# A change to a kernel

A Trainium2 kernel in raw Bass. Each change is traced through the code before it is run; then its result is given, and at the end why.

## The inputs

The reference program's inputs, by name, type and shape:

~~~text
L0_attn_x: float32 [16, 512, 256]
L0_attn_time_mix_k: float32 [1, 1, 256]
L0_attn_time_mix_v: float32 [1, 1, 256]
L0_attn_time_mix_r: float32 [1, 1, 256]
L0_attn_time_decay: float32 [16, 16]
L0_attn_time_first: float32 [16, 16]
L0_attn_Wk: float32 [256, 256]
L0_attn_Wv: float32 [256, 256]
L0_attn_Wr: float32 [256, 256]
L0_attn_Wo: float32 [256, 256]
L0_attn_ln_g: float32 [256]
L0_attn_ln_b: float32 [256]
L0_ffn_gate_weight: float32 [8, 256]
L0_ffn_w_gate: float32 [8, 128, 256]
L0_ffn_w_up: float32 [8, 128, 256]
L0_ffn_w_down: float32 [8, 256, 128]
L0_ffn_ws_gate: float32 [256, 256]
L0_ffn_ws_up: float32 [256, 256]
L0_ffn_ws_down: float32 [256, 256]
~~~

## The kernel

This version passes the check below. Parts that the changes do not touch are left out, as marked.

~~~python
from contextlib import ExitStack
import concourse.bass as bass
from concourse import mybir
F32 = mybir.dt.float32
F16 = mybir.dt.float16
U32 = mybir.dt.uint32
I32 = mybir.dt.int32
ALU = mybir.AluOpType
ACT = mybir.ActivationFunctionType
AX = mybir.AxisListType
P = 128
EPS = 1e-5
TOPK = 2
ROUTE_SCALE = 2.5
W_SCALE = 256.0
W_UNSCALE = 1.0 / W_SCALE
NSEQ, T, C = 16, 512, 256
NE, NSH = 8, 2
NCH = NSH + NE
KC, NT = C // P, T // P
GU = 2 * KC * P
CW = GU + C
GROUPS = 4
PER = NSEQ // GROUPS
BLOCKS = PER * T * TOPK // P + NE
QUADS = BLOCKS // 4
assert BLOCKS % 4 == 0
REGION = PER * T + P
X_ROWS = NE * REGION + P
Y_ROWS = BLOCKS * P
MIX_K, MIX_V, MIX_R, DECAY, FIRST, LN_G, LN_B = range(7)
N_ROWS, N_XT, N_XQ, N_Y, N_HID, N_XC = 3, 2, 3, 2, 2, 2
N_BANKS, N_OUT = 6, 2
HALVES = 2
GATE_0, UP_0, GATE_1, UP_1, DOWN = range(5)
SPLITS = ((0, NSH), (NSH, NSH + 4), (NSH + 4, NCH))
def group_of(s):
    return s // PER
class Plan:
    BEHIND = {"top2": "weights", "choose": "places", "route_exp": "weights"}
    def __init__(self):
        self.tasks, self.after, self.urgency, self.begun, self.not_before = {}, {}, {}, {}, {}
        self.engines = {e: [] for e in ("pe", "act", "dve", "pool", "sp")}
    def add(self, engine, name, key, us, urgency, after=(), lag=0.1, not_before=0.0):
        self.tasks[name, key] = engine, us, lag
        self.not_before[name, key] = not_before
        self.after[name, key] = [a for a in after if a is not None]
        self.urgency[name, key] = urgency
    def run(self, takes, frees, follows):
        n_free = {"bank": N_BANKS, "out": N_OUT, "xt": N_XT, "xq": N_XQ, "rows": N_ROWS, "hid": N_HID, "y": N_Y,
                  "norm": 1, "got0": 1, "got1": 1}
        free = {kind: [(-1.0, b, None) for b in range(n)] for kind, n in n_free.items()}
        has, had = {}, {}
        order = {e: [] for e in self.engines}
        line = {}
        turn = {}
        over, busy = {}, {e: 0.0 for e in order}
        left = {k: len(a) for k, a in self.after.items()}
        users = {}
        for k, a in self.after.items():
            for b in a:
                users.setdefault(b, []).append(k)
        ready = {e: [] for e in order}
        for k, n in left.items():
            if n == 0:
                ready[self.tasks[k][0]].append(k)
        events = [(at, None) for at in {0.0, *self.not_before.values()}]
        now, pair = 0.0, None
        while events:
            events.sort(key=lambda e: e[0])
            now = events[0][0]
            while events and events[0][0] <= now:
                _, k = events.pop(0)
                if k is None:
                    continue
                over[k] = now
                for taker, kind, b in frees(k):
                    free[kind].append((now, has[taker, kind][b], (taker, b)))
                for u in users.get(k, ()):
                    left[u] -= 1
                    if left[u] == 0:
                        ready[self.tasks[u][0]].append(u)
            for e in order:
                if busy[e] > now:
                    continue
                best = None
                for k in ready[e]:
                    if self.not_before[k] > now:
                        continue
                    stream = follows(k)
                    if stream and stream[1] is not None:
                        if stream[1] not in turn.get(stream[0], {}):
                            continue
                        n = turn[stream[0]][stream[1]]
                        if line.get((k[0], stream[0]), 0) != n:
                            continue
                        if k[0] in self.BEHIND and line.get((self.BEHIND[k[0]], stream[0]), 0) < n:
                            continue
                    if any(len(free[kind]) < n for kind, n in takes(k)):
                        continue
                    if k[0] == "gate_up" and pair not in (None, k[1]):
                        continue
                    if best is None or self.urgency[k] < self.urgency[best]:
                        best = k
                if best is None:
                    continue
                k = best
                ready[e].remove(k)
                if k[0] == "gate_up":
                    pair = (*k[1][:3], k[1][3] + 1) if k[1][0] == "S" and k[1][3] + 1 < NSH else None
                for kind, n in takes(k):
                    free[kind].sort(key=lambda f: f[0])
                    got = [free[kind].pop(0) for _ in range(n)]
                    has[k, kind] = [b for _, b, _ in got]
                    had[k, kind] = [old for _, _, old in got]
                stream = follows(k)
                if stream:
                    if stream[1] is None:
                        mine = turn.setdefault(stream[0], {})
                        mine[stream[2]] = len(mine)
                    else:
                        line[k[0], stream[0]] = line.get((k[0], stream[0]), 0) + 1
                order[e].append(k)
                self.begun[k] = now
                _, us, lag = self.tasks[k]
                busy[e] = now + us
                events.append((now + us, None))
                events.append((now + us + lag, k))
        missing = [k for k in self.tasks if k not in over]
        assert not missing, missing[:20]
        return order, has, had, turn, max(over.values())
def schedule():
    plan = Plan()
    add = plan.add
    PACE = 46.0
    FIRST_A = 14.0
    FIRST_T = 150.0
    A_LEAD = 188.0
    A_GAP = 16.0
    E_LEAD = 63.0
    B_LAG = 60.0
    EB_LAG = 57.0
    t_at = {s: FIRST_T + PACE * s for s in range(NSEQ)}
    a_at = {s: FIRST_A + 11.0 * s if s < 2 * PER else t_at[group_of(s) * PER] - A_LEAD + A_GAP * (s % PER)
            for s in range(NSEQ)}
    b_at = {s: t_at[s] + B_LAG for s in range(NSEQ)}
    add("act", "w_hi", (0, 0), 0.3, -9, lag=14.0)
    add("dve", "w_lo", (0, 0), 0.3, -9, [("w_hi", (0, 0))])
    last_split = 0
    for i, at in ((1, 2.0), (2, 24.0), (3, 40.0)):
        add("act", "w_hi", (i, 0), 2.6, at, [("w_hi", (last_split, 0))])
        add("dve", "w_lo", (i, 0), 3.2, at, [("w_hi", (i, 0)), ("w_lo", (last_split, 0))])
        last_split = i
    add("act", "w_hi", (4, 0), 5.0, 60, [("w_hi", (3, 0))])
    add("dve", "w_lo", (4, 0), 5.2, 60, [("w_hi", (4, 0)), ("w_lo", (3, 0))])
    add("pe", "o_bias", (), 0.9, 62, [("w_hi", (4, 0))])
    add("act", "o_bias_out", (), 0.4, 63, [("o_bias", ())])
    add("dve", "o_scale", (), 0.7, 63, [("o_bias", ()), ("w_lo", (4, 0))])
    add("pe", "o_mean", (), 0.9, 64, [("o_scale", ())])
    add("dve", "o_center", (), 0.9, 65, [("o_mean", ())])
    add("act", "w_hi", (5, 0), 0.6, 66, [("o_center", ())])
    add("dve", "w_lo", (5, 0), 0.7, 67, [("w_hi", (5, 0))])
    def back(name, s, *more):
        return (name, (s - 1, *more)) if s > 0 else None
    def moments(n, s, at, after):
        add("dve", "stats", (n, s), 1.9, at, after + [("rstd", (n, s - 1)) if s else None],
            not_before=at - 5 if n == "1" and s >= 2 * PER else 0.0)
        add("pool", "rstd", (n, s), 2.45, at + 2, [("stats", (n, s)), ("norm", (n, s - 1)) if s else None])
    def rows_of(f, s, n, at):
        add("act", "norm", (n, s), 2.1, at + 5, [("rstd", (n, s))])
        add("act", "row_hi", (f, s), 1.05, at + 8, [("norm", (n, s))])
        add("dve", "row_lo", (f, s), 1.25, at + 9, [("row_hi", (f, s))])
        add("sp", "turn_rows", (f, s), 5.3, at + 10, [("row_lo", (f, s))], lag=1.6)
        for c in range(NSH):
            chunk("S", f, s, c, at + 19 + 2 * c, [("turn_rows", (f, s)), ("w_lo", (1, 0))])
        add("dve", "resid", (f, s), 1.32, at + 27, [("down", ("S", f, s, c)) for c in range(NSH)])
        add("pe", "router", (f, s), 0.6, at + 18, [("turn_rows", (f, s)), ("w_lo", (0, 0))])
        add("dve", "top2", (f, s), 1.55, at + 20, [("router", (f, s))])
        add("pool", "route_exp", (f, s), 1.7, at + 21, [("top2", (f, s))])
        add("dve", "choose", (f, s), 0.95, at + 22, [("top2", (f, s))])
        add("pe", "rank", (f, s), 0.4, at + 23, [("choose", (f, s))])
        add("dve", "weights", (f, s), 1.0, at + 25, [("route_exp", (f, s))])
        add("dve", "places", (f, s), 1.0, at + 24,
            [("rank", (f, s)), ("y_places", (f, group_of(s) - 1)) if s >= PER and s % PER == 0 else None])
        for j in range(NT):
            add("pool", "scatter", (f, s, j), 2.4, at + 26, [("places", (f, s))], lag=2.5)
    def chunk(what, f, a, b, at, after):
        key = (what, f, a, b)
        add("pe", "gate_up", key, 3.3 if what == "E" else 2.75, at, after)
        add("act", "silu", key, 0.6, at + 1.5, [("gate_up", key)])
        add("dve", "gated", key, 0.7, at + 2, [("silu", key)])
        add("act", "hidden_hi", key, 0.63, at + 3, [("gated", key)])
        add("dve", "hidden_lo", key, 0.72, at + 4, [("hidden_hi", key)])
        add("pe", "down", key, 1.45, at + 5, [("hidden_lo", key)])
    def experts(f, g, at, gap):
        rows = [(f, s) for s in range(g * PER, (g + 1) * PER)]
        before_this = ("A", g - 1) if f == "A" else ("B", g - 1)
        add("pe", "total", (f, g), 0.1, at - 20, [("choose", rows[-1])])
        add("dve", "table", (f, g), 2.0, at - 19, [("total", (f, g))])
        add("pe", "table_turn", (f, g), 0.2, at - 18, [("table", (f, g))])
        add("dve", "table_out", (f, g), 0.2, at - 17, [("table_turn", (f, g))])
        add("dve", "y_places", (f, g), 1.6, at, [("table", (f, g)), ("places", rows[-1])])
        add("sp", "tails", (f, g), 5.2, at - 17, [("table", (f, g))], lag=2.0)
        scattered = [("scatter", (*fs, j)) for fs in rows for j in range(NT)]
        for q in range(QUADS):
            add("sp", "fetch", (f, g, q), 5.9, at - 10 + gap * q,
                [("tails", (f, g)), ("table_out", (f, g))] + scattered, lag=1.8)
            key = ("E", f, g, q)
            chunk(*key, at + gap * q, [("fetch", (f, g, q)), ("w_lo", (3, 0))])
            add("act", "evac", key, 1.1, at + gap * q + 8, [("down", key)])
            add("sp", "y_store", (f, g, q), 0.6, at + gap * q + 9, [("evac", key)], lag=3.6)
    def gathered(f, s, at):
        g = group_of(s)
        for h in range(HALVES):
            add("pool", "gather", (f, s, h), 4.9, at + h,
                [("y_store", (f, g, QUADS - 1)), ("y_places", (f, g))], lag=2.0)
            add("dve", "combine", (f, s, h), 1.85, at + 8 + h, [("gather", (f, s, h)), ("resid", (f, s)),
                                                              ("weights", (f, s))])
    for s in range(NSEQ):
        at = a_at[s]
        if s < PER:
            add("sp", "load", (s,), 0.6, -20 + s, lag=4.0 + 3 * s)
        else:
            add("sp", "load", (s,), 0.6, at - 12, [("load", (s - 1,)), ("w_lo", (3, 0)) if s >= 2 * PER else None],
                lag=4.0)
        moments("1", s, at, [("load", (s,))])
        rows_of("A", s, "1", at)
        at = t_at[s]
        gathered("A", s, at - 14)
        moments("2", s, at, [("combine", ("A", s, h)) for h in range(HALVES)])
        add("act", "norm", ("2", s), 2.1, at + 5, [("rstd", ("2", s)), ("bonus", (s - 1, KC - 1)) if s else None])
        add("pool", "bias", (s,), 2.5, at + 8, [("norm", ("2", s)), ("o_bias_out", ())])
        add("pe", "turn2", (s,), 1.3, at + 7, [("norm", ("2", s))])
        for m in range(KC):
            add("act", "turn_hi", (s, m), 0.6, at + 9 + m, [("turn2", (s,))] + ([("r_proj", (s - N_XC,))] if s >= N_XC else []))
            add("dve", "turn_lo", (s, m), 0.7, at + 10 + m, [("turn_hi", (s, m))])
        for m in range(KC):
            add("pe", "kv_proj", (s, m), 5.3, at + 13 + m,
                [("turn_lo", (s, k)) for k in range(KC)] + [("w_lo", (4, 0))]
                + ([("kv_proj", (s, m - 1))] if m else []))
            add("act", "k_copy", (s, m), 0.62, at + 20 + 2 * m,
                [("kv_proj", (s, m)), back("scan_turn", s), back("o_lo", s)])
            add("dve", "kv", (s, m), 0.7, at + 21 + 2 * m, [("k_copy", (s, m))])
            add("dve", "scan", (s, m), 1.22, at + 22 + 2 * m, [("kv", (s, m))])
            add("dve", "bonus", (s, m), 0.77, at + 23 + 2 * m, [("scan", (s, m))])
        add("pe", "r_proj", (s,), 5.3, at + 21, [("kv_proj", (s, KC - 1))])
        for m in range(KC):
            add("act", "r_copy", (s, m), 0.62, at + 26, [("r_proj", (s,)), back("receive", s)])
        add("dve", "receive", (s,), 1.25, at + 28, [("bonus", (s, m)) for m in range(KC)]
            + [("r_copy", (s, m)) for m in range(KC)])
        add("pe", "scan_turn", (s,), 1.2, at + 30, [("receive", (s,))])
        add("act", "o_hi", (s,), 1.05, at + 30, [("receive", (s,)), back("out_proj", s)])
        add("dve", "o_lo", (s,), 1.3, at + 31, [("o_hi", (s,))])
        add("dve", "stats_o", (s,), 1.9, at + 32, [("scan_turn", (s,)), back("rstd_o", s)])
        add("pool", "rstd_o", (s,), 1.5, at + 34, [("stats_o", (s,)), back("out_resid", s)])
        add("pe", "out_proj", (s,), 2.7, at + 33, [("o_lo", (s,)), ("o_hi", (s,)), ("w_lo", (5, 0))])
        add("dve", "out_resid", (s,), 1.75, at + 37, [("rstd_o", (s,)), ("out_proj", (s,)), ("bias", (s,))])
        at = b_at[s]
        moments("3", s, at, [("out_resid", (s,))])
        rows_of("B", s, "3", at)
        gathered("B", s, b_at[(group_of(s) + 1) * PER - 1] + 100 + 12 * (s % PER))
        add("sp", "store", (s,), 0.6, at + 200, [("combine", ("B", s, h)) for h in range(HALVES)])
    for g in range(GROUPS):
        experts("A", g, t_at[g * PER] - E_LEAD, 5.0)
        experts("B", g, b_at[(g + 1) * PER - 1] + EB_LAG, 5.0)
    uses = {"turn2": 2, "kv_proj": 2, "r_proj": 2, "scan_turn": 2, "out_proj": 2, "router": 1, "rank": 1,
            "total": 1, "table_turn": 1, "o_bias": 1, "o_mean": 1, "gate_up": 2}
    def takes(k):
        name, key = k
        if name == "down":
            return (("out", 2),) if key[0] == "E" or key[3] == 0 else ()
        if name in uses:
            return (("bank", uses[name]),)
        if name == "norm" and key[0] != "2":
            return (("norm", 1),)
        if name == "gather":
            return ((f"got{key[2]}", 1),)
        return {"turn_rows": (("xt", 1),), "fetch": (("xq", 1),), "row_hi": (("rows", 1),),
                "silu": (("hid", 1),), "evac": (("y", 1),)}.get(name, ())
    done_of = {}
    def frees(k):
        name, key = k
        out = []
        def gone(taker, kind, b, count=1):
            done_of[taker, kind, b] = done_of.get((taker, kind, b), 0) + 1
            if done_of[taker, kind, b] == count:
                out.append((taker, kind, b))
        if name == "silu":
            gone(("gate_up", key), "bank", 0)
        elif name == "gated":
            gone(("gate_up", key), "bank", 1)
        elif name == "turn_lo":
            gone(("turn2", key[:1]), "bank", key[1])
        elif name == "k_copy":
            gone(("kv_proj", key), "bank", 0)
        elif name == "kv":
            gone(("kv_proj", key), "bank", 1)
        elif name == "r_copy":
            gone(("r_proj", key[:1]), "bank", key[1])
        elif name in ("stats_o", "out_resid", "evac", "resid"):
            taker = {"stats_o": ("scan_turn", key), "out_resid": ("out_proj", key), "evac": ("down", key),
                     "resid": ("down", ("S", *key, 0))}[name]
            for b in range(2):
                gone(taker, "out" if name in ("evac", "resid") else "bank", b)
        elif name in ("top2", "places", "table", "table_out", "o_scale", "o_center"):
            taker = {"top2": "router", "places": "rank", "table": "total", "table_out": "table_turn",
                     "o_scale": "o_bias", "o_center": "o_mean"}[name]
            gone((taker, key), "bank", 0)
        if name == "row_lo":
            gone(("norm", ("1" if key[0] == "A" else "3", key[1])), "norm", 0)
        elif name == "scatter":
            gone(("row_hi", key[:2]), "rows", 0, NT)
        elif name == "gate_up" and key[0] == "E":
            gone(("fetch", key[1:]), "xq", 0)
        elif name == "down":
            gone(("silu", key), "hid", 0)
        elif name == "combine":
            gone(("gather", key), f"got{key[2]}", 0)
        elif name == "y_store":
            gone(("evac", ("E", *key)), "y", 0)
        if (name == "gate_up" and key[0] == "S") or name == "router":
            gone(("turn_rows", key[1:3] if name == "gate_up" else key), "xt", 0, NSH + 1)
        return out
    def follows(k):
        name, key = k
        if name == "norm" and key[0] != "2":
            return "rows", None, ("A" if key[0] == "1" else "B", key[1])
        if name in ("row_hi", "row_lo", "turn_rows", "router", "top2", "route_exp", "choose", "rank",
                    "weights", "places"):
            return "rows", key
        if name == "gate_up":
            return "chunks", None, key
        if name in ("silu", "gated", "hidden_hi", "hidden_lo", "down"):
            return "chunks", key
        if name == "fetch":
            return "quads", None, key
        return None
    return plan.run(takes, frees, follows)
def program(nc, x, w_chunks, w_attn, w_router, channels, consts_in, xs, ys, out):
    order, has, had, streams, _ = schedule()
    nth = {}
    for tasks in order.values():
        seen = {}
        for name, key in tasks:
            seen[name] = nth[name, key] = seen.get(name, 0) + 1
    def val(name, *key, per=1, part=None):
        return (nth[name, key] - 1) * per + (per if part is None else part + 1)
# ... lines 348 to 351 left out
    assert quads == [key[1:] for key in chunks if key[0] == "E"]
    row_sets = list(streams["rows"])
    row_no = {fs: n for n, fs in enumerate(row_sets)}
    got_by = [[key for name, key in order["pool"] if name == "gather" and key[2] == h] for h in range(HALVES)]
    with ExitStack() as ctx:
        def sb(name, shape, dt=F32):
            return ctx.enter_context(nc.sbuf_tensor(name, shape, dt))
        def sem(name):
            return ctx.enter_context(nc.semaphore(name))
        ps = ctx.enter_context(nc.psum_tensor("ps", [P, 8, 512], F32))
# ... lines 362 to 389 left out
        norm32 = sb("norm32", [P, NT, C])
        rows = sb("rows", [P, N_ROWS, NT, 2 * C], F16)
        xt = sb("xt", [P, N_XT, 2 * KC, T], F16)
        xq = sb("xq", [P, N_XQ, 2 * KC, T], F16)
        y_sb = sb("y_sb", [P, N_Y, NT, C])
        hid = sb("hid", [P, N_HID, T])
        hid_h = sb("hid_h", [P, N_HID, T], F16)
        hid_l = sb("hid_l", [P, N_HID, T], F16)
# ... lines 398 to 408 left out
        LNS = ("1", "2", "3", "o")
# ... lines 410 to 518 left out
        def uses(n, buf, of):
            return (n - buf + of - 1) // of
        def bank_of(name, key, b):
            return has[(name, key), "out" if name == "down" else "bank"][b] + (N_BANKS if name == "down" else 0)
        block = ctx.enter_context(nc.Block())
        @block.sync
        def _(sp):
            x_tok = x.rearrange("s (j p) c -> s p j c", p=P)
            out_tok = out.rearrange("s (j p) c -> s p j c", p=P)
            SP_ONLY = [mybir.EngineType.SP]
            def load(s):
                if s >= NSEQ // 2:
                    sp.wait_ge(w_split, 4)
                if s >= 4:
                    sp.wait_ge(x_in[s % 4], 16 * (s // 4))
                sp.dma_start(acc[:, s], x_tok[s]).then_inc(x_in[s % 4], 16)
            def turn_rows(f, s):
                n = row_no[f, s]
                sp.wait_ge(row_hi_done, val("row_hi", f, s))
                sp.wait_ge(row_lo_done, val("row_lo", f, s))
                if n >= N_XT:
                    old = row_sets[n - N_XT]
                    sp.wait_ge(up_done, chunk_no["S", *old, NSH - 1] + 1)
                    sp.wait_ge(router_done, val("router", *old))
                for j in range(NT):
                    sp.dma_start_transpose(xt[:, n % N_XT, :, j * P:(j + 1) * P],
                                           rows[:, n % N_ROWS, j, :]).then_inc(xt_in[n % N_XT], 16)
            def tails(f, g):
                sp.wait_ge(table_done, val("table", f, g))
                to = xs[f, g]
                at = nc.values_load_multi_w_load_instructions(
                    tail_at[0:1, :], engines=SP_ONLY, min_val=0, max_val=NE * REGION - P,
                    skip_runtime_bounds_check_because="counts are at most the group's tokens")[1]
                for e in range(NE):
                    sp.dma_start(to[bass.ds(at[e], P), :], zeros[:]).then_inc(tails_in, 16)
                sp.dma_start(to[NE * REGION:NE * REGION + P, :], zeros[:]).then_inc(tails_in, 16)
            def fetch(f, g, q):
# ... lines 556 to 567 left out
                for i in range(4):
                    sp.dma_start_transpose(xq[:, n % N_XQ, :, i * P:(i + 1) * P],
                                           xs[f, g][bass.ds(at[i], P), :])\
                        .then_inc(xq_in[n % N_XQ], 16)
            def y_store(f, g, q):
                n = quad_no[f, g, q]
                sp.wait_ge(evac_done, val("evac", "E", f, g, q, per=2))
                sp.dma_start(ys[f, g][4 * q * P:4 * (q + 1) * P, :].rearrange("(j p) c -> p j c", p=P),
                             y_sb[:, n % N_Y]).then_inc(y_stored[n % N_Y], 16)
            def store(s):
                sp.wait_ge(combined, max(val("combine", "B", s, h) for h in range(HALVES)))
                sp.dma_start(out_tok[s], acc[:, s]).then_inc(stored, 16)
# ... lines 580 to 590 left out
            for name, key in tasks:
                if not (name == "load" and key[0] < PER):
                    do[name](*key)
            sp.wait_ge(stored, 16 * NSEQ)
        @block.gpsimd
        def _(pool):
# ... lines 597 to 623 left out
            def rstd_o(s):
                pool.wait_ge(moments_done["o"], s + 1)
                g.tensor_scalar(var_eps["o"][:], mean_var["o"][:, :, 1], EPS, W_SCALE * W_SCALE,
                                ALU.add, ALU.mult).then_inc(var_done["o"], 1)
                pool.wait_ge(var_done["o"], s + 1)
                if s > 0:
                    pool.wait_ge(out_resid_done, val("out_resid", s - 1, per=NT))
                g.tensor_tensor(rstd_t["o"][:], var_eps["o"][:], neg_half[:], ALU.pow)\
                    .then_inc(rstd_done["o"], 1)
            def route_exp(f, s):
                pool.wait_ge(max_done, val("top2", f, s))
                if row_no[f, s] > 0:
                    pool.wait_ge(weight_step, 4 * row_no[f, s] - 3)
                g.tensor_tensor(p_exp[:], inv_e[:], best[:, :, 0:TOPK], ALU.pow)\
                    .then_inc(exp_done, 1)
            def scatter(f, s, j):
                n = row_no[f, s]
                pool.wait_ge(pos_done, val("places", f, s))
                pool.wait_ge(row_hi_done, val("row_hi", f, s))
                pool.wait_ge(row_lo_done, val("row_lo", f, s))
                for k in range(TOPK):
                    g.indirect_dma_start(
                        out=xs[f, group_of(s)],
                        out_offset=bass.IndirectOffsetOnAxis(ap=pos[:, n % N_ROWS, j, k:k + 1], axis=0),
                        in_=rows[:, n % N_ROWS, j, :], in_offset=None)\
                        .then_inc(scattered[n % N_ROWS], 16)
            def gather(f, s, h):
# ... lines 651 to 665 left out
            def bias(s):
                pool.wait_ge(bias_out, 1)
                pool.wait_ge(norm_done["2"], s + 1)
                g.tensor_tensor(acc[:, s], acc[:, s],
                                o_bias[:].unsqueeze(1).to_broadcast([P, NT, C]), ALU.add)\
                    .then_inc(biased, 1)
# ... lines 672 to 676 left out
        def _(pe):
            expert_cols = {}
            def bank_free(name, key, b):
                old = had[(name, key), "out" if name == "down" else "bank"][b]
                if old:
                    (old_name, old_key), old_b = old
                    pe.wait_ge(*released(old_name, old_key, old_b))
                return bank_of(name, key, b)
            def gate_up(what, f, *which):
                key = (what, f, *which)
                if what == "S":
# ... lines 688 to 693 left out
                    for b, done in ((0, gate_done), (1, up_done)):
                        bank = bank_free("gate_up", key, b)
                        for k in range(KC):
                            hi, lo = xt[:, n % N_XT, k, :], xt[:, n % N_XT, KC + k, :]
                            nc.tensor.matmul(ps[:, bank, :], w_hi[2 * k + b][:, cols], hi, start=(k == 0), stop=False)
                            nc.tensor.matmul(ps[:, bank, :], w_hi[2 * k + b][:, cols], lo, start=False, stop=False)
# ... lines 700 to 713 left out
                for b, done in ((0, gate_done), (1, up_done)):
                    bank = bank_free("gate_up", key, b)
                    for j in range(4):
                        half = ps[:, bank, j * P:(j + 1) * P]
                        cols = bass.ds(first[j], P)
                        for k in range(KC):
                            hi = xq[:, n % N_XQ, k, j * P:(j + 1) * P]
                            lo = xq[:, n % N_XQ, KC + k, j * P:(j + 1) * P]
                            nc.tensor.matmul(half, w_hi[2 * k + b][:, cols], hi, start=(j == 0 and k == 0),
                                             stop=False, skip_group_check=True)
                            nc.tensor.matmul(half, w_hi[2 * k + b][:, cols], lo, start=False, stop=False,
                                             skip_group_check=True)
                            mm = nc.tensor.matmul(half, w_lo[2 * k + b][:, cols], hi, start=False,
                                                  stop=(j == 3 and k == KC - 1), skip_group_check=True)
                    mm.then_inc(done, 1)
            def down(what, f, *which):
# ... lines 730 to 740 left out
                for j in range(NT):
                    tok = slice(j * P, (j + 1) * P)
                    half = ps[:, out[j // 2], (j % 2) * C:(j % 2 + 1) * C].rearrange("p (h n) -> p h n", h=2)
                    cols = slice(which[1] * P, (which[1] + 1) * P) if what == "S" else bass.ds(expert_cols[key][j], P)
                    nc.tensor.matmul(half, hid_h[:, b, tok], w_hi[DOWN][:, :, cols], start=(first and j % 2 == 0),
                                     stop=False, skip_group_check=True)
                    nc.tensor.matmul(half, hid_l[:, b, tok], w_hi[DOWN][:, :, cols], start=False, stop=False,
                                     skip_group_check=True)
                    mm = nc.tensor.matmul(half, hid_h[:, b, tok], w_lo[DOWN][:, :, cols], start=False,
                                          stop=(last and j % 2 == 1), skip_group_check=True)
                mm.then_inc(down_done, 1)
            def router(f, s):
# ... lines 753 to 757 left out
                for j in range(NT):
                    tok = slice(j * P, (j + 1) * P)
                    cell = ps[:, bank, j * 2 * NE:(j + 1) * 2 * NE]
                    for k in range(KC):
                        nc.tensor.matmul(cell, xt[:, n % N_XT, k, tok],
                                         r_both[:, k, :, :].rearrange("p h e -> p (h e)"),
                                         start=(j == 0 and k == 0), stop=False, skip_group_check=True)
                        mm = nc.tensor.matmul(cell[:, 0:NE], xt[:, n % N_XT, KC + k, tok], r_both[:, k, 0, :],
                                              start=False, stop=(j == NT - 1 and k == KC - 1),
                                              skip_group_check=True)
                mm.then_inc(router_done, 1)
# ... lines 769 to 783 left out
            def total(f, g):
                bank = bank_free("total", (f, g), 0)
                pe.wait_ge(carry_done, val("choose", f, (g + 1) * PER - 1))
                nc.tensor.matmul(ps[:, bank, 0:NE], ones[:], carry[f][:, 0, :], start=True, stop=True)\
                    .then_inc(total_done, 1)
            def table_turn(f, g):
                bank = bank_free("table_turn", (f, g), 0)
                pe.wait_ge(table_done, val("table", f, g))
                nc.tensor.transpose(ps[0:2, bank, 0:BLOCKS], rows_of[0:BLOCKS, :], ident[0:BLOCKS, 0:BLOCKS])\
                    .then_inc(table_turned, 1)
            def turn2(s):
                pe.wait_ge(norm_done["2"], s + 1)
                for m in range(KC):
                    bank = bank_free("turn2", (s,), m)
                    for j in range(NT):
                        mm = nc.tensor.transpose(ps[:, bank, j * P:(j + 1) * P],
                                                 norm2[:, j, m * P:(m + 1) * P], ident[:])
                    mm.then_inc(turned2, 1)
# ... lines 802 to 820 left out
            def kv_proj(s, m):
                if m == 0 and s == 0:
                    pe.wait_ge(w_split, 5)
                pe.wait_ge(turn_hi_done, val("turn_hi", s, KC - 1))
                pe.wait_ge(turn_lo_done, val("turn_lo", s, KC - 1))
                for b, done in ((0, k_done), (1, v_done)):
                    bank = bank_free("kv_proj", (s, m), b)
                    project(s, bank, b, m).then_inc(done, 1)
            def r_proj(s):
                for m in range(KC):
                    bank = bank_free("r_proj", (s,), m)
                    project(s, bank, 2, m).then_inc(r_done, 1)
            def scan_turn(s):
                pe.wait_ge(received, s + 1)
                for b in range(2):
                    bank = bank_free("scan_turn", (s,), b)
                    for j in range(2):
                        for m in range(KC):
                            t0 = (2 * b + j) * P
                            mm = nc.tensor.transpose(ps[:, bank, j * C + m * P:j * C + (m + 1) * P],
                                                     state[:, m, t0:t0 + P], ident[:])
                mm.then_inc(scan_turned, 1)
            def out_proj(s):
# ... lines 844 to 848 left out
                for b in range(2):
                    for j in range(2):
                        tok = slice((2 * b + j) * P, (2 * b + j + 1) * P)
                        half = ps[:, bank[b], j * C:(j + 1) * C]
                        for k in range(KC):
                            nc.tensor.matmul(half, oh[:, k, tok], ao_hi[:, k, :], start=(k == 0 and j == 0),
                                             stop=False, skip_group_check=True)
                            nc.tensor.matmul(half, oh[:, k, tok], ao_lo[:, k, :], start=False, stop=False,
                                             skip_group_check=True)
                            mm = nc.tensor.matmul(half, ol[:, k, tok], ao_hi[:, k, :], start=False,
                                                  stop=(k == KC - 1 and j == 1), skip_group_check=True)
                    mm.then_inc(out_proj_done, 1)
            def o_bias_mm():
                bank = bank_free("o_bias", (), 0)
                pe.wait_ge(attn_in, 16)
                pe.wait_ge(wide_done, 1)
                for k in range(KC):
                    mm = nc.tensor.matmul(ps[:, bank, 0:C], b_wide[:, k, :], a_stage[:, 3, k, :],
                                          start=(k == 0), stop=(k == KC - 1))
                mm.then_inc(bias_done, 1)
            def o_mean():
                bank = bank_free("o_mean", (), 0)
                pe.wait_ge(scaled_done, 1)
                for k in range(KC):
                    mm = nc.tensor.matmul(ps[:, bank, 0:C], ones32, a_stage[:, 3, k, :],
                                          start=(k == 0), stop=(k == KC - 1))
                mm.then_inc(mean_done, 1)
# ... lines 876 to 883 left out
        def _(act):
# ... lines 885 to 918 left out
            def silu(*key):
                i = chunk_no[key]
                act.wait_ge(gate_done, i + 1)
                if i >= N_HID:
                    act.wait_ge(lo_done, i + 1 - N_HID)
                nc.scalar.activation(hid[:, i % N_HID, :], ps[:, bank_of("gate_up", key, 0), :], ACT.Silu,
                                     scale=W_UNSCALE).then_inc(silu_done, 1)
            def hidden_hi(*key):
                i = chunk_no[key]
                act.wait_ge(gated_done, i + 1)
                if i >= N_HID:
                    act.wait_ge(down_done, i + 1 - N_HID)
                nc.scalar.copy(hid_h[:, i % N_HID, :], hid[:, i % N_HID, :]).then_inc(hi_done, 1)
            def evac(*key):
                n = quad_no[key[1:]]
                act.wait_ge(down_done, chunk_no[key] + 1)
                if n >= N_Y:
                    act.wait_ge(y_stored[n % N_Y], 16 * (n // N_Y))
                for b in range(2):
                    nc.scalar.copy(y_sb[:, n % N_Y, 2 * b:2 * b + 2, :].rearrange("p j c -> p (j c)"),
                                   ps[:, bank_of("down", key, b), :]).then_inc(evac_done, 1)
            def norm(n, s):
                act.wait_ge(rstd_done[n], s + 1)
                to = norm2 if n == "2" else norm32
                if n == "2" and s > 0:
                    act.wait_ge(bonus_done, val("bonus", s - 1, KC - 1))
                if n != "2" and row_no["A" if n == "1" else "B", s] > 0:
                    act.wait_ge(row_lo_done, row_no["A" if n == "1" else "B", s])
                for j in range(NT):
                    ins = nc.scalar.activation(to[:, j, :], acc[:, s, j, :], ACT.Identity,
                                               bias=shift_t[n][:, j:j + 1], scale=rstd_t[n][:, j:j + 1])
                ins.then_inc(norm_done[n], 1)
            def row_hi(f, s):
                n = row_no[f, s]
                act.wait_ge(norm_done["1" if f == "A" else "3"], s + 1)
                if n >= N_ROWS:
                    act.wait_ge(scattered[n % N_ROWS], 16 * NT * TOPK * (n // N_ROWS))
                nc.scalar.copy(rows[:, n % N_ROWS, :, 0:C], norm32[:]).then_inc(row_hi_done, 1)
            def turn_hi(s, m):
                act.wait_ge(turned2, 2 * s + m + 1)
                if s >= N_XC:
                    act.wait_ge(r_done, 2 * (s - N_XC + 1))
                nc.scalar.copy(xc_h[:, s % N_XC, m, :], ps[:, bank_of("turn2", (s,), m), :])\
                    .then_inc(turn_hi_done, 1)
            def k_copy(s, m):
                act.wait_ge(k_done, 2 * s + m + 1)
                if s > 0:
                    act.wait_ge(scan_turned, s)
                    act.wait_ge(o_lo_done, s)
                nc.scalar.activation(k_sb[:, m, :], ps[:, bank_of("kv_proj", (s, m), 0), :], ACT.Copy,
                                     scale=W_UNSCALE).then_inc(k_copied, 1)
            def r_copy(s, m):
                act.wait_ge(r_done, 2 * s + m + 1)
                if s > 0:
                    act.wait_ge(received, s)
                nc.scalar.activation(r_sb[:, m, :], ps[:, bank_of("r_proj", (s,), m), :], ACT.Copy,
                                     scale=W_UNSCALE).then_inc(r_copied, 1)
            def o_hi(s):
                act.wait_ge(received, s + 1)
                if s > 0:
                    act.wait_ge(out_proj_done, 2 * s)
                nc.scalar.copy(oh[:], state[:]).then_inc(o_hi_done, 1)
            def o_bias_out():
                act.wait_ge(bias_done, 1)
                nc.scalar.copy(o_bias[:], ps[:, bank_of("o_bias", (), 0), 0:C]).then_inc(bias_out, 1)
# ... lines 984 to 992 left out
        def _(dve):
# ... lines 994 to 996 left out
                def low(lo, full, hi):
                    return v.scalar_tensor_tensor(out=lo, in0=full, scalar=W_SCALE, in1=hi, op0=ALU.mult,
                                                  op1=ALU.subtract)
# ... lines 1000 to 1023 left out
            def gated(*key):
                i = chunk_no[key]
                dve.wait_ge(up_done, i + 1)
                dve.wait_ge(silu_done, i + 1)
                v.scalar_tensor_tensor(out=hid[:, i % N_HID, :], in0=ps[:, bank_of("gate_up", key, 1), :],
                                       scalar=W_UNSCALE, in1=hid[:, i % N_HID, :], op0=ALU.mult,
                                       op1=ALU.mult).then_inc(gated_done, 1)
            def hidden_lo(*key):
                i = chunk_no[key]
                dve.wait_ge(hi_done, i + 1)
                v.tensor_tensor(hid_l[:, i % N_HID, :], hid[:, i % N_HID, :], hid_h[:, i % N_HID, :], ALU.subtract)\
                    .then_inc(lo_done, 1)
            def resid(f, s):
                dve.wait_ge(down_done, chunk_no["S", f, s, NSH - 1] + 1)
                dve.wait_ge(norm_done["1" if f == "A" else "3"], s + 1)
                for b in range(2):
                    some = acc[:, s, 2 * b:2 * b + 2, :].rearrange("p j c -> p (j c)")
                    v.scalar_tensor_tensor(out=some, in0=ps[:, bank_of("down", ("S", f, s, 0), b), :],
                                           scalar=0.5 * W_UNSCALE, in1=some, op0=ALU.mult, op1=ALU.add)\
                        .then_inc(resid_done, 1)
# ... lines 1044 to 1088 left out
            def row_lo(f, s):
                n = row_no[f, s]
                dve.wait_ge(row_hi_done, val("row_hi", f, s))
                some = rows[:, n % N_ROWS]
                v.tensor_tensor(some[:, :, C:2 * C], norm32[:], some[:, :, 0:C], ALU.subtract)\
                    .then_inc(row_lo_done, 1)
# ... lines 1095 to 1214 left out
            def table_out_(f, g):
                dve.wait_ge(table_turned, val("table_turn", f, g))
                v.tensor_copy(tab[f, g][:], ps[0:2, bank_of("table_turn", (f, g), 0), 0:BLOCKS])\
                    .then_inc(table_out, 1)
            def turn_lo(s, m):
                dve.wait_ge(turn_hi_done, val("turn_hi", s, m))
                if s >= N_XC:
                    dve.wait_ge(r_done, 2 * (s - N_XC + 1))
                v.tensor_tensor(xc_l[:, s % N_XC, m, :], ps[:, bank_of("turn2", (s,), m), :],
                                xc_h[:, s % N_XC, m, :], ALU.subtract).then_inc(turn_lo_done, 1)
            def kv(s, m):
                dve.wait_ge(k_copied, 2 * s + m + 1)
                dve.wait_ge(v_done, 2 * s + m + 1)
                dve.wait_ge(turned2, 2 * s + 2)
                v.scalar_tensor_tensor(out=kv_sb[:, m, :], in0=ps[:, bank_of("kv_proj", (s, m), 1), :],
                                       scalar=W_UNSCALE, in1=k_sb[:, m, :], op0=ALU.mult, op1=ALU.mult)\
                    .then_inc(kv_done, 1)
            def scan(s, m):
                dve.wait_ge(kv_done, 2 * s + m + 1)
                v.tensor_tensor_scan(state[:, m, :], decay[:, m:m + 1].to_broadcast([P, T]), kv_sb[:, m, :],
                                     0.0, ALU.mult, ALU.add).then_inc(scan_done, 1)
            def bonus(s, m):
                dve.wait_ge(scan_done, 2 * s + m + 1)
                v.scalar_tensor_tensor(out=state[:, m, :], in0=kv_sb[:, m, :], scalar=chan[:, FIRST, m:m + 1],
                                       in1=state[:, m, :], op0=ALU.mult, op1=ALU.add).then_inc(bonus_done, 1)
            def receive(s):
                dve.wait_ge(bonus_done, 2 * s + 2)
                dve.wait_ge(r_copied, 2 * s + 2)
                v.tensor_tensor(state[:], state[:], r_sb[:], ALU.mult).then_inc(received, 1)
            def o_lo(s):
                dve.wait_ge(o_hi_done, s + 1)
                if s > 0:
                    dve.wait_ge(out_proj_done, 2 * s)
                v.tensor_tensor(ol[:], state[:], oh[:], ALU.subtract).then_inc(o_lo_done, 1)
            def out_resid(s):
                dve.wait_ge(rstd_done["o"], s + 1)
                dve.wait_ge(biased, s + 1)
                for j in range(NT):
                    if j % 2 == 0:
                        dve.wait_ge(out_proj_done, 2 * s + j // 2 + 1)
                    half = ps[:, bank_of("out_proj", (s,), j // 2), (j % 2) * C:(j % 2 + 1) * C]
                    v.scalar_tensor_tensor(out=acc[:, s, j, :], in0=half, scalar=rstd_t["o"][:, j:j + 1],
                                           in1=acc[:, s, j, :], op0=ALU.mult, op1=ALU.add)\
                        .then_inc(out_resid_done, 1)
            def o_scale():
                dve.wait_ge(bias_done, 1)
                for k in range(KC):
                    ins = v.tensor_scalar(a_stage[:, 3, k, :], a_stage[:, 3, k, :], chan[:, LN_G, k:k + 1],
                                          None, ALU.mult)
                ins.then_inc(scaled_done, 1)
            def o_center():
                dve.wait_ge(mean_done, 1)
                for k in range(KC):
                    ins = v.tensor_tensor(a_stage[:, 3, k, :], a_stage[:, 3, k, :],
                                          ps[:, bank_of("o_mean", (), 0), 0:C], ALU.subtract)
                ins.then_inc(centered, 1)
# ... lines 1271 to 1288 left out
def kernel(**inputs):
# ... lines 1290 to 1293 left out
    def lhs(w):
        return w.T.reshape(KC, P, -1).transpose(1, 0, 2)
    chunks = []
    shared = a["L0_ffn_ws_gate"].shape[0] // P
    for c in range(shared):
        rows = slice(c * P, (c + 1) * P)
        chunks.append((a["L0_ffn_ws_gate"][rows], a["L0_ffn_ws_up"][rows],
                       a["L0_ffn_ws_down"][:, rows]))
    for e in range(a["L0_ffn_w_gate"].shape[0]):
        chunks.append((a["L0_ffn_w_gate"][e], a["L0_ffn_w_up"][e], a["L0_ffn_w_down"][e]))
# ... lines 1304 to 1312 left out
    constants = {"ident": np.eye(P, dtype=np.float32),
                 "earlier": np.triu(np.ones((P, P), np.float16), 1),
                 "experts": np.tile(experts, (P, 1)), "region": np.tile(experts * REGION, (P, 1)),
# ... lines 1316 to 1322 left out
    args = [nc.dram_tensor(k, v.shape, mybir.dt.from_np(v.dtype), kind="ExternalInput").ap()
            for k, v in arrays.items()]
    out = nc.dram_tensor("out_0_dram", a["L0_attn_x"].shape, F32, kind="ExternalOutput").ap()
    xs = {(f, g): nc.dram_tensor(f"xs{f}{g}", [X_ROWS, 2 * C], F16).ap() for f in "AB" for g in range(GROUPS)}
    ys = {(f, g): nc.dram_tensor(f"ys{f}{g}", [Y_ROWS, C], F32).ap() for f in "AB" for g in range(GROUPS)}
# ... lines 1328 to 1331 left out
~~~

## The check

Each version is built for the chip and then run in the instruction-level simulator with its race detector on. The run must end, and the outputs must be finite and agree with the reference within bounds. A version can fail by a data race, a semaphore race, a deadlock, NaN or inf, wrong values, a read of memory that it has not written, or a refusal by the build. The simulator fills memory that was never written with NaN and refuses most reads of bytes that still belong to an earlier tile.

## Change 1, to the kernel above

~~~diff
--- before.py
+++ after.py
@@ -132,14 +132,14 @@
 def schedule():
     plan = Plan()
     add = plan.add
-    PACE = 46.0
+    PACE = 44.0
     FIRST_A = 14.0
     FIRST_T = 150.0
-    A_LEAD = 188.0
-    A_GAP = 16.0
+    A_LEAD = 186.0
+    A_GAP = 17.0
     E_LEAD = 63.0
-    B_LAG = 60.0
-    EB_LAG = 57.0
+    B_LAG = 65.0
+    EB_LAG = 20.0
     t_at = {s: FIRST_T + PACE * s for s in range(NSEQ)}
     a_at = {s: FIRST_A + 11.0 * s if s < 2 * PER else t_at[group_of(s) * PER] - A_LEAD + A_GAP * (s % PER)
             for s in range(NSEQ)}
~~~

### Trace

1. The diff, by hunk. One hunk, all inside `schedule()`.
   - `PACE` 46→44 shifts `t_at[s]` for s ≥ 1, and through it `a_at` for s ≥ 8 and `b_at`.
   - `A_LEAD` 188→186 and `A_GAP` 16→17 shift `a_at` for s ≥ 8.
   - `B_LAG` 60→65 shifts `b_at`. `EB_LAG` 57→20 shifts the urgency of the B experts.
   - No buffer, bank count, semaphore, shape or emitted instruction changes by name. What can change is the order on the five queues, and with it `nth`, `has`, `had` and `streams`.

2. The new numbers.
   - `t_at` is 150, 194, ..., 810 (was 840 for s=15).
   - `a_at[8]` = 502-186 = 316 and `a_at[11]` = 367.
   - `b_at[3]` = 150+132+65 = 347. B experts of group 0 sit at 367 (was 405), and A experts of group 2 at 502-63 = 439 (was 455).
   - QUADS = (2048·2/128+8)/4 = 10, so B0 spans 367 to 412 and A2 spans 439 to 484. Before, these were 405 to 450 and 455 to 500. The two urgency ranges lie further apart than before.
   - For the last group, B3 is at 810+65+20 = 895.

3. Can a smaller urgency start a task early? `run` puts k in `ready` only when `left[u] == 0`, and all `after` tasks must be over. `fetch` for B0 still lists `tails`, `table_out` and all 16 `scatter` tasks. The 20 only ranks ready work. `not_before=at - 5` uses `a_at` for s ≥ 8, so 311 for s=8; its time event is in `events`, so nothing stalls on it.

4. Do waits keep up with a new order? Counts come from `val`, which reads `nth` of the same order, or from `chunk_no`, `row_no` and `quad_no`.
   - Fixed counts such as `2 * s + m + 1` on `k_done` need s and m in order. `kv_proj (s,1)` lists `(s,0)`, and `norm ("2", s)` lists `bonus (s-1, KC-1)`, so sequences cannot swap.
   - `rstd_done[n] >= s+1` needs s in order; `stats` lists `rstd (n, s-1)`.

5. Single buffers in the attention part.
   - `k_sb` and `state`: `k_copy` for s=1 waits `scan_turned` 1 and `o_lo_done` 1; the s=15 trip waits 15.
   - `r_sb`: `r_copy` waits `received, s`.
   - `norm2`: the wait on `bonus_done` for s-1 follows `turned2` through `kv`.
   - `oh`: `out_proj_done, 2 * s`, that is 2 for s=1 and 30 for s=15. These carry any order.

6. Rotating buffers where A and B rows interleave differently.
   - `rows` slot n%3: `row_hi` at n=3 waits `scattered[0]` for 16·4·2·1 = 128, at n=31 `scattered[1]` for 128·10.
   - `turn_rows` of n-3 also reads that slot. Its data feeds `router`, then `top2`, `choose`, `rank` and `places`, which `scatter` waits for by `pos_done`, so the read is over.
   - `xt` waits both `up_done` and `router_done` of n-2.
   - `norm32` waits `row_lo_done` ≥ n.
   - `hid`, `hid_h` and `hid_l` go by `chunk_no`: chunk i waits `lo_done` and `down_done` i-1, and `follows` keeps chunks in line.

7. PSUM. `bank_free` takes the previous holder from `had` and waits on `released` for it, so a new allocation brings its own wait. The Trainium skill makes a shared bank and quadrant a collision between engines; this wait precedes the TensorE write. The body of `released` is left out.

8. Could a wait stand that the plan lacks, giving a cycle? `scatter` is absent from `follows`, so the plan could free a `rows` slot of set n-2 before that of n-3, while `row_hi` waits on slot n%3. Urgency `at + 26` and one `pos_done` line make scatters normally go in row order. `places` is in line, and sets become ready in that order. A reversal needs a later set of lower urgency to be ready while an earlier one waits, and a cycle needs more still. Possible, not shown.

9. The builder's own check: `assert quads == [key[1:] for key in chunks if key[0] == "E"]`. Fetch order and gate_up order rest on urgencies with the same 10-unit offset. A mismatch needs A2 quads fetched, then B0 fetched late yet overtaking at PE. B0's rank of 357 for fetch against 429 for A2 favours B0, and the gap widened, but B0's rows now rank 5 later after `t_at`. It cannot be settled by hand; it stays the main doubt, as a refusal.

10. `table`, `choose`, `gather`, `fetch`, `y_places` and others are partly left out, so `tail_at` reuse between groups and the guards on `ys` reads are not judged.

11. Forecast: the change reranks tasks and the waits are recomputed from the resulting order. The riskiest new access is `row_hi` into a reused `rows` slot under a new A/B interleaving, closed by `act.wait_ge(scattered[n % N_ROWS], ...)`. A pass is expected; the quad-order assertion is the next likeliest outcome, then a hidden order dependence.

Verdict before the run: it passes the check (chance of passing: 74 in 100).

### Result

The version deadlocked.

~~~text
DeadlockException: Deadlock detected!
simulate(): machine quiescent with 10 timeline(s) still parked — deadlock:
  Core 0: PE waits for SP, SP waits for PE.
  Core 0: PE is stuck at I-13970 (EventSemaphore, just before kernel.py:762): xt_in1 (Sem114) is 576 and must be >= 640. SP I-1555 (DmaTransposeAnt, kernel.py:544) would add 16, but comes 1 instruction after I-1554, where SP is stuck; 27 more instructions would add to it.
  Core 0: SP is stuck at I-1554 (EventSemaphore, just before kernel.py:544): up_done (Sem128) is 68 and must be >= 78. PE I-14146 (Matmult, kernel.py:726) would add 1, but comes 124 instructions after I-13970, where PE is stuck; 75 more instructions would add to it.
  Core 0: PL is stuck at I-4816 (RegisterMove, just before kernel.py:662): combined (Sem194) is 20 and must be >= 21. DVE I-28598 (TensorScalarPtr, kernel.py:1053) would add 1, but comes 14 instructions after I-28576, where DVE is stuck; 43 more instructions would add to it.
  Core 0: DVE is stuck at I-28576 (TensorScalarPtr, kernel.py:1256): out_proj_done (Sem212) is 12 and must be >= 13. PE I-14002 (Matmult, kernel.py:858) would add 1, but comes 30 instructions after I-13970, where PE is stuck
~~~

## Trying a fix

PE stands at `router` and wants `xt_in1` at 640, ten sets of 64, so row set 19. SP stands in that set's `turn_rows`: slot 19 % 2 makes it wait for the last shared chunk of set 17, number 77, and `up_done` is 68 of 78. PE issues those chunks after the router of set 19. The plan allowed it because `free["xt"]` hands out any free slot, so set 18, done first, released one; the program uses `n % N_XT`. The urgencies moved together produce this order; no single constant is the fault. The plan must hand out the slot the program uses. Hidden PE lines index by `n`, so the plan is the place. `rows`, `xq` and `y` have the same slip. Rotation also relies on quad order, so `gate_up` is held to fetch order.

~~~diff
--- before.py
+++ after.py
@@ -56,4 +56,5 @@
         turn = {}
         over, busy = {}, {e: 0.0 for e in order}
+        taken = {kind: 0 for kind in ("xt", "xq", "rows", "y")}
         left = {k: len(a) for k, a in self.after.items()}
         users = {}
@@ -99,4 +100,10 @@
                     if any(len(free[kind]) < n for kind, n in takes(k)):
                         continue
+                    if any(kind in taken and taken[kind] % n_free[kind] not in [b for _, b, _ in free[kind]]
+                           for kind, _ in takes(k)):
+                        continue
+                    if k[0] == "gate_up" and k[1][0] == "E" \
+                            and turn["quads"][k[1][1:]] != line.get(("gate_up", "quads"), 0):
+                        continue
                     if k[0] == "gate_up" and pair not in (None, k[1]):
                         continue
@@ -109,6 +116,10 @@
                 if k[0] == "gate_up":
                     pair = (*k[1][:3], k[1][3] + 1) if k[1][0] == "S" and k[1][3] + 1 < NSH else None
+                    if k[1][0] == "E":
+                        line["gate_up", "quads"] = line.get(("gate_up", "quads"), 0) + 1
                 for kind, n in takes(k):
-                    free[kind].sort(key=lambda f: f[0])
+                    free[kind].sort(key=lambda f: (kind in taken and f[1] != taken[kind] % n_free[kind], f[0]))
+                    if kind in taken:
+                        taken[kind] += n
                     got = [free[kind].pop(0) for _ in range(n)]
                     has[k, kind] = [b for _, b, _ in got]
~~~

`turn_rows` of set 19 can now be planned only after both shared chunks and the router of set 17, so the router of set 19 follows them on PE and the cycle is gone. The earlier holder never depends on its successor, so the plan itself should finish. The added holds reorder all queues, which may expose another wait, in left-out lines, that the plan lacks. No storage or semaphore count grows. A pass is likely, with that hidden wait as the main risk. Chance of passing: 80 in 100.

The patched version passed the check.

The run confirms the cure: slots in the plan now rotate as in the program; the patched version was not run on a chip. It rules out plans that take a slot out of turn, which the program's rotation never does. "`rows`, `xq` and `y` have the same slip" is false for `xq`: the quad assertion already ties its release to fetch order. That no single constant is at fault, and the `gate_up` hold, were not tested alone. `y` still needs `evac` in quad order, which `follows` does not enforce directly: it holds `down` in line, and each routed `down` takes both `out` banks, which `evac` frees, so the plan keeps that order.

## Why change 1 failed

A planner that frees slots by kind must offer the slot that the program will use, or the order that it gives must be shown to meet the program's waits. The rule comes from the code: `Plan.run` let `turn_rows` take any free `xt` slot, while the emitted code waits for set n-2. `gate_up` opens the "chunks" stream and is not held to row order, so set 18 could free its slot before set 17. Before the change, only the order that the old constants gave protected these lines.

A chip would hang too: the code's waits form a cycle, which the Trainium skill's page on debugging hangs lists as a cause (an unsatisfiable set of semaphore waits).

The trace in hindsight. Step 6 fell short at a true statement: "`xt` waits both `up_done` and `router_done` of n-2." It took those waits as protection against overwriting and never asked whether PE's order meets them.

Step 8 raised the right kind of fault, a slot freed out of turn, but tested only `rows`, where scatters tend to run in row order, and stopped at "Possible, not shown".

For `xt` the printed code showed the gap: `free[kind].sort(key=lambda f: f[0])` hands out the earliest freed slot, `frees` releases it after `NSH + 1` users, and `follows` returns `"chunks", None, key` for `gate_up`.

Step 11's claim that the waits are recomputed from the order is true of those built with `val`, `row_no`, `chunk_no` or `quad_no`, the deciding wait on `up_done` among them, but gives no freedom from cycles. Its forecast of a pass was wrong; what it ranked last, a hidden order dependence, is what happened. Its choice of riskiest access, `row_hi` into a reused `rows` slot, was wrong: the cycle ran through `xt`. The assertion in step 9 did not fire, since the program reached the simulator. The patched version passed with every changed constant kept, so the new constants need not be taken back once the plan keeps slot order.

To carry over. When scheduling constants change, check for each rotating buffer that the planner hands out the same slot as the emitted `n % N`; if it may hand out another free slot, check that each queue's order still meets the wait on set n-N.
